# A change to a kernel

A Trainium2 kernel in raw Bass. Each change is traced through the code before it is run; then its result is given, and at the end why.

## The inputs

From the reference program:

~~~python
kernel_name = 'mk_dlrm_tower_d1_rec_r8_109c0c'
~~~

The reference program's inputs, by name, type and shape:

~~~text
dense_ctx: float32 [512, 16]
ids: int32 [512, 32]
tbl_0: float32 [125000, 64]
tbl_1: float32 [1250, 64]
tbl_2: float32 [1250, 64]
tbl_3: float32 [1000, 64]
tbl_4: float32 [1250, 64]
tbl_5: float32 [1000, 64]
tbl_6: float32 [125000, 64]
tbl_7: float32 [1000, 64]
tbl_8: float32 [125000, 64]
tbl_9: float32 [1000, 64]
tbl_10: float32 [1000, 64]
tbl_11: float32 [1000, 64]
tbl_12: float32 [1250, 64]
tbl_13: float32 [1250, 64]
tbl_14: float32 [1250, 64]
tbl_15: float32 [1250, 64]
tbl_16: float32 [12500, 64]
tbl_17: float32 [12500, 64]
tbl_18: float32 [1000, 64]
tbl_19: float32 [1000, 64]
tbl_20: float32 [1250, 64]
tbl_21: float32 [1250, 64]
tbl_22: float32 [12500, 64]
tbl_23: float32 [12500, 64]
tbl_24: float32 [1250, 64]
tbl_25: float32 [12500, 64]
tbl_26: float32 [1250, 64]
tbl_27: float32 [1000, 64]
tbl_28: float32 [1250, 64]
tbl_29: float32 [1000, 64]
tbl_30: float32 [1000, 64]
tbl_31: float32 [1000, 64]
W_top1: float32 [208, 512]
b_top1: float32 [512]
W_top2: float32 [512, 256]
b_top2: float32 [256]
W_top3: float32 [256, 1]
L0_rec_W1: float32 [128, 1024]
L0_rec_b1: float32 [128]
L0_rec_W2: float32 [128, 2048]
L0_rec_b2: float32 [128]
~~~

## The kernel

This version passes the check below.

~~~python
from contextlib import ExitStack
import concourse.bass as bass
from concourse import mybir
ALU = mybir.AluOpType
ACT = mybir.ActivationFunctionType
F32 = mybir.dt.float32
F32R = mybir.dt.float32r
I32 = mybir.dt.int32
P = 128
BANK = 512
B, F, D = 512, 32, 64
NC = 2
N = NC * BANK
UB = N // D
U = B // UB
Q = P // F
NG = UB // Q
T1 = 4
A_ARR, B_ARR = 2, F // Q
HG = 64 // A_ARR
T2 = A_ARR * B_ARR
HSTEP = Q
FAR = "far"
MULT1 = (0, 1, 2, FAR, 3)
PAIRS2 = T2 // 2
RING = 8
SPLIT = ((2, 3), (4, 5), (10, 11), (12, 13))
RESTS = (2, 3, 6, 7)
GRING = 2
ADDED = 5
ADD_K, ADD_N = 1, 1
MULT_ORDER = (0, 1, 2, 3, 4, 6, 7, 8, 9, 5, 10, 11, 12, 13, 14, 15)
AHEAD = 6
WHOLE = tuple(q for q in range(T2) if not any(q in group for group in SPLIT))
ORDER2 = WHOLE + tuple(q for group in SPLIT for q in group)
NW = len(WHOLE)
PLACE = {q: n for n, q in enumerate(ORDER2)}
BS = 2
GBS = 4
XF = F // 2
XC = P // (NC * XF)
XK = XC * XF
CTX = 16
N1, N2 = 512, 256
HEAD_LOADS = 6
HEAD_PARTS = (slice(0, B - 2 * UB), slice(B - 2 * UB, B))
def build(nc, ids, offs, table, w1a, w1b, w1x, minus, b1, w2, b2, wt1z1, wt1z2, bt1, wt2, bt2, wt3, ctxT, out):
    rows = nc.dram_tensor("rows", (U, 2 * F, N), F32, kind="Internal").ap()
    def field_rows(unit, first, step):
        return bass.AP(rows.tensor, (unit * 2 * F + first) * N, [[N, F], [step * N, Q], [1, N]])
    def side_src(unit, side, c):
        return bass.AP(rows.tensor, (unit * 2 * F + side * XF) * N + c * BANK, [[N, XF], [0, XC], [1, BANK]])
    def store_dst(unit, copy):
        return bass.AP(rows.tensor, (unit * 2 + copy) * F * N, [[NG * D, P], [1, NG * D]])
    ctx = ExitStack()
    with ctx:
        def sb(name, shape, dt=F32):
            return ctx.enter_context(nc.sbuf_tensor(name, shape, dt))
        def pb(name, shape):
            return ctx.enter_context(nc.psum_tensor(name, shape, F32))
        def sem(name):
            return ctx.enter_context(nc.semaphore(name))
        ids_sb = sb("ids_sb", [P, U * NG], I32)
        offs_sb = sb("offs_sb", [P, 1], I32)
        idx = sb("idx", [P, U * NG], I32)
        gathered = sb("gathered", [P, GBS, NG * D])
        same = sb("same", [P, N])
        roll = sb("roll", [P, BS, B_ARR, N])
        x_sides = sb("x_sides", [P, 2, BANK])
        xa = sb("xa", [P, A_ARR, N])
        x1 = sb("x1", [P, N])
        feat1 = sb("feat1", [P, T1, N])
        feat2 = sb("feat2", [P, RING, N])
        feat_x = sb("feat_x", [P, BANK])
        part_x = sb("part_x", [P, BANK], F32R)
        split_x = sb("split_x", [P, BANK], F32R)
        part = sb("part", [P, GRING, 2, N], F32R)
        rest = sb("rest", [P, GRING, 2, N], F32R)
        w1_sb = sb("w1_sb", [P, T1, P])
        w1b_sb = sb("w1b_sb", [P, T1, P])
        w1x_sb = sb("w1x_sb", [P, 2, P])
        w1x_sum = sb("w1x_sum", [P, P])
        w1x_part = sb("w1x_part", [P, P], F32R)
        w1x_split = sb("w1x_split", [P, P], F32R)
        minus_sb = sb("minus_sb", [P, 2])
        w2_sb = sb("w2_sb", [P, T2, P])
        w2_part = sb("w2_part", [P, T2 - NW, P], F32R)
        w2_rest = sb("w2_rest", [P, T2 - NW, P], F32R)
        b1_sb, b2_sb = sb("b1_sb", [P, 1]), sb("b2_sb", [P, 1])
        bt1_sb = sb("bt1_sb", [P, N1 // P])
        bt2_sb = sb("bt2_sb", [P, N2 // P])
        wt3_sb = sb("wt3_sb", [P, N2 // P])
        z1, z2 = sb("z1", [P, B]), sb("z2", [P, B])
        wt1z1_sb, wt1z2_sb = same[:, 0:N1], same[:, N1:2 * N1]
        wt2_sb = x_sides[:].rearrange("p s (k n) -> p (s k) n", n=N2)
        late = roll[:, U % BS]
        t1 = late[:, 0:2].rearrange("p a (n b) -> p (a n) b", b=B)
        t2 = late[:, 2].rearrange("p (n b) -> p n b", b=B)
        y_sb = x1[0:1, 0:B]
        x1_ps = pb("x1_ps", [P, 2, N])
        x2_ps = pb("x2_ps", [P, 2, N])
        head_ps = x1_ps[:].rearrange("p a (n b) -> p (a n) b", b=B)
        top2_ps = x2_ps[:, U % 2].rearrange("p (n b) -> p n b", b=B)
        y_ps = x2_ps[0:1, (U - 1) % 2, 0:B]
        s_ids, s_idx = sem("s_ids"), sem("s_idx")
        s_gather = [sem(f"s_gather{g}") for g in range(GBS)]
        s_store = [sem(f"s_store{g}") for g in range(GBS)]
        s_store_first = sem("s_store_first")
        s_w1, s_w2, s_bias, s_head, s_ctx = sem("s_w1"), sem("s_w2"), sem("s_bias"), sem("s_head"), sem("s_ctx")
        s_sides = sem("s_sides")
        s_same = sem("s_same")
        s_roll = [[sem(f"s_roll{s}_{j}") for j in range(B_ARR)] for s in range(BS)]
        s_xa = [sem(f"s_xa{i}") for i in range(A_ARR)]
        s_w1_ready, s_w2_part, s_w2_rest = sem("s_w1_ready"), sem("s_w2_part"), sem("s_w2_rest")
        s_pair1, s_far, s_pair2 = sem("s_pair1"), sem("s_far"), sem("s_pair2")
        s_part_x, s_split_x, s_part, s_rest = sem("s_part_x"), sem("s_split_x"), sem("s_part"), sem("s_rest")
        s_minus, s_added = sem("s_minus"), sem("s_added")
        s_mult1, s_mult2 = sem("s_mult1"), sem("s_mult2")
        s_x1, s_x2 = sem("s_x1"), sem("s_x2")
        s_top1, s_t1, s_top2, s_t2 = sem("s_top1"), sem("s_t1"), sem("s_top2"), sem("s_t2")
        s_y_ps, s_y, s_out = sem("s_y_ps"), sem("s_y"), sem("s_out")
        def stores(unit):
            return (unit // GBS + (unit % GBS > 0)) * 32
        def mult1(unit, tile):
            return unit * len(MULT1) + MULT1.index(tile) + 1
        def mult2(unit, q):
            return unit * T2 + MULT_ORDER.index(q) + 1
        def feat_free(unit, q):
            n = unit * T2 + q - RING
            return mult2(n // T2, n % T2) if n >= 0 else 0
        def pair2(unit, p):
            return unit * PAIRS2 + p + 1
        def group(unit, k):
            return unit * len(SPLIT) + k + 1
        block = ctx.enter_context(nc.Block())
        @block.gpsimd
        def _(pool):
            def gather(u):
                g = u % GBS
                if u == GBS:
                    pool.wait_ge(s_store_first, 32)
                elif u > GBS:
                    pool.wait_ge(s_store[g], stores(u - GBS))
                for n in range(NG):
                    pool.indirect_dma_start(
                        gathered[:, g, n * D:(n + 1) * D], None, table,
                        bass.IndirectOffsetOnAxis(ap=idx[:, u * NG + n:u * NG + n + 1], axis=0)).then_inc(s_gather[g], 16)
            def store(u):
                g = u % GBS
                pool.wait_ge(s_gather[g], (u // GBS + 1) * (16 * NG))
                for copy in range(2):
                    pool.dma_start(store_dst(u, copy), gathered[:, g]).then_inc(s_store[g], 16)
            pool.wait_ge(s_ids, 32)
            nc.gpsimd.tensor_tensor(idx[:], ids_sb[:], offs_sb[:].to_broadcast([P, U * NG]), ALU.add).then_inc(s_idx, 1)
            pool.wait_ge(s_idx, 1)
            def add_feat(u):
                pool.wait_ge(s_minus, u + 1)
                pool.dma_start(rest[:, ADD_K % GRING, ADD_N, :], feat2[:, ADDED % RING, :],
                               accum_op=ALU.add).then_inc(s_added, 16)
            gather(0)
            gather(1)
            for u in range(2, AHEAD):
                gather(u)
                store(u - 1)
            for u in range(U):
                if u + AHEAD < U:
                    gather(u + AHEAD)
                if u + AHEAD <= U:
                    store(u + AHEAD - 1)
                add_feat(u)
        @block.sync
        def _(sp):
            def stored(u):
                sp.wait_ge(s_store[u % GBS], stores(u))
            def load_same(u):
                sp.dma_start(same[:], field_rows(u, 0, 0)).then_inc(s_same, 16)
            def load_roll(u, j):
                if u >= BS:
                    sp.wait_ge(s_pair2, pair2(u - BS, (T2 - B_ARR + j) // 2))
                sp.dma_start(roll[:, u % BS, j, :], field_rows(u, Q * j, 1)).then_inc(s_roll[u % BS][j], 16)
            def load_sides(u):
                for side in range(2):
                    for c in range(NC):
                        sp.dma_start(x_sides[c * XK:(c + 1) * XK, side], side_src(u, side, c)).then_inc(s_sides, 16)
            def load_xa(u, i):
                if u >= 1:
                    sp.wait_ge(s_pair2, pair2(u - 1, ((i + 1) * B_ARR - 1) // 2))
                src = x1[i:i + (HG - 1) * HSTEP + 1:HSTEP]
                sp.dma_start(xa[:, i, :], src.unsqueeze(1).to_broadcast([HG, Q, N])).then_inc(s_xa[i], 16)
            def load_layer1(u):
                if u >= 1:
                    sp.wait_ge(s_pair1, u * 2)
                load_same(u)
                load_roll(u, 0)
                load_roll(u, 1)
                if u >= 1:
                    sp.wait_ge(s_far, u)
                load_sides(u)
                load_roll(u, 2)
                load_roll(u, 3)
            def load_layer2(u):
                for j in range(T1, B_ARR):
                    load_roll(u, j)
            sp.dma_start(ids_sb[:], ids).then_inc(s_ids, 16)
            sp.dma_start(offs_sb[:], offs).then_inc(s_ids, 16)
            sp.dma_start(w1_sb[:], w1a).then_inc(s_w1, 16)
            sp.dma_start(w1b_sb[:], w1b).then_inc(s_w1, 16)
            sp.dma_start(w1x_sb[:], w1x).then_inc(s_w1, 16)
            sp.dma_start(minus_sb[:], minus).then_inc(s_w1, 16)
            sp.dma_start(b1_sb[:], b1).then_inc(s_bias, 16)
            sp.dma_start(b2_sb[:], b2).then_inc(s_bias, 16)
            sp.dma_start(w2_sb[:], w2).then_inc(s_w2, 16)
            sp.wait_ge(s_gather[0], 16 * NG)
            for copy in range(2):
                sp.dma_start(store_dst(0, copy), gathered[:, 0]).then_inc(s_store_first, 16)
            sp.wait_ge(s_store_first, 32)
            load_layer1(0)
            stored(1)
            load_layer1(1)
            load_layer2(0)
            sp.wait_ge(s_x1, 1)
            for i in range(A_ARR):
                load_xa(0, i)
            load_layer2(1)
            for dst, src in ((bt1_sb, bt1), (bt2_sb, bt2), (wt3_sb, wt3)):
                sp.dma_start(dst[:], src).then_inc(s_head, 16)
            for t in range(U - 1):
                sp.wait_ge(s_x1, t + 2)
                load_xa(t + 1, 0)
                if t + 2 < U:
                    stored(t + 2)
                    load_layer1(t + 2)
                else:
                    sp.dma_start(z1[0:(CTX - 1) * HSTEP + 1:HSTEP], ctxT).then_inc(s_ctx, 16)
                    for dst, src in ((wt1z1_sb, wt1z1), (wt1z2_sb, wt1z2), (wt2_sb, wt2)):
                        sp.dma_start(dst, src).then_inc(s_head, 16)
                load_xa(t + 1, 1)
                if t + 2 < U:
                    load_layer2(t + 2)
            sp.wait_ge(s_y, 1)
            sp.dma_start(out.rearrange("b o -> o b"), y_sb).then_inc(s_out, 16)
            sp.wait_ge(s_out, 16)
        @block.vector
        def _(dve):
            def split_rows(dst, value, rounded, column):
                return nc.vector.scalar_tensor_tensor(dst, rounded.bitcast(F32), minus_sb[:, column:column + 1],
                                                      value, ALU.mult, ALU.add)
            def rolled(u, j):
                dve.wait_ge(s_roll[u % BS][j], (u // BS + 1) * 16)
            def products1(u, n):
                dve.wait_ge(s_same, (u + 1) * 16)
                for j in (2 * n, 2 * n + 1):
                    rolled(u, j)
                if u >= 1:
                    dve.wait_ge(s_mult1, mult1(u - 1, 2 * n + 1))
                tiles = slice(2 * n, 2 * n + 2)
                nc.vector.tensor_tensor(feat1[:, tiles], same[:].unsqueeze(1).to_broadcast([P, 2, N]),
                                        roll[:, u % BS, tiles], ALU.mult).then_inc(s_pair1, 1)
            def products_far(u):
                dve.wait_ge(s_sides, (u + 1) * (16 * 2 * NC))
                if u >= 1:
                    dve.wait_ge(s_split_x, u)
                nc.vector.tensor_tensor(feat_x[:], x_sides[:, 0], x_sides[:, 1], ALU.mult).then_inc(s_far, 1)
            def split_far(u):
                dve.wait_ge(s_part_x, u + 1)
                if u >= 1:
                    dve.wait_ge(s_mult1, mult1(u - 1, FAR))
                split_rows(split_x[:], feat_x[:], part_x[:], 1).then_inc(s_split_x, 1)
            def layer1(u):
                products1(u, 0)
                products_far(u)
                products1(u, 1)
                split_far(u)
            def form_rest(u, k):
                q = SPLIT[k][0]
                n = len(SPLIT[k]) - (k == ADD_K)
                slot = q % RING
                dve.wait_ge(s_part, group(u, k))
                nc.vector.tensor_tensor(rest[:, k % GRING, 0:n, :], feat2[:, slot:slot + n, :],
                                        part[:, k % GRING, 0:n, :].bitcast(F32), ALU.subtract).then_inc(s_rest, 1)
            def layer2(u):
                for p in range(PAIRS2):
                    q = 2 * p
                    i, j = divmod(q, B_ARR)
                    if j == 0:
                        dve.wait_ge(s_xa[i], (u + 1) * 16)
                    if i == 0 and j >= T1:
                        rolled(u, j)
                        rolled(u, j + 1)
                    past = max(feat_free(u, q), feat_free(u, q + 1))
                    if past > 0:
                        dve.wait_ge(s_mult2, past)
                    slot = q % RING
                    nc.vector.tensor_tensor(feat2[:, slot:slot + 2, :], xa[:, i, :].unsqueeze(1).to_broadcast([P, 2, N]),
                                            roll[:, u % BS, j:j + 2, :], ALU.mult).then_inc(s_pair2, 1)
                    for k, after in enumerate(RESTS):
                        if after == p:
                            form_rest(u, k)
            dve.wait_ge(s_w1, 64)
            nc.vector.tensor_tensor(w1_sb[:], w1_sb[:], w1b_sb[:], ALU.add).then_inc(s_w1_ready, 1)
            nc.vector.tensor_tensor(w1x_sum[:], w1x_sb[:, 0], w1x_sb[:, 1], ALU.add).then_inc(s_w1_ready, 1)
            dve.wait_ge(s_w1_ready, 2)
            nc.vector.tensor_copy(w1x_part[:], w1x_sum[:]).then_inc(s_w1_ready, 1)
            dve.wait_ge(s_w1_ready, 3)
            split_rows(w1x_split[:], w1x_sum[:], w1x_part[:], 0).then_inc(s_w1_ready, 1)
            dve.wait_ge(s_w2, 16)
            nc.vector.tensor_copy(w2_part[:], w2_sb[:, NW:]).then_inc(s_w2_part, 1)
            dve.wait_ge(s_w2_part, 1)
            nc.vector.tensor_tensor(w2_rest[:], w2_sb[:, NW:], w2_part[:].bitcast(F32), ALU.subtract).then_inc(s_w2_rest, 1)
            layer1(0)
            for t in range(U):
                if t + 1 < U:
                    layer1(t + 1)
                layer2(t)
            dve.wait_ge(s_y_ps, len(HEAD_PARTS))
            nc.vector.tensor_copy(y_sb, y_ps).then_inc(s_y, 1)
        @block.scalar
        def _(act):
            def round_far(u):
                act.wait_ge(s_far, u + 1)
                if u >= 1:
                    act.wait_ge(s_split_x, u)
                nc.scalar.activation(part_x[:], feat_x[:], ACT.Copy).then_inc(s_part_x, 1)
            def round_part(u, k):
                q, n = SPLIT[k][0], len(SPLIT[k])
                slot = q % RING
                act.wait_ge(s_pair2, pair2(u, q // 2))
                if k >= GRING:
                    act.wait_ge(s_mult2, mult2(u, SPLIT[k - GRING][-1]))
                elif u >= 1:
                    act.wait_ge(s_mult2, mult2(u - 1, SPLIT[k - GRING][-1]))
                nc.scalar.activation(part[:, k % GRING, 0:n, :], feat2[:, slot:slot + n, :], ACT.Copy).then_inc(s_part, 1)
            def negate(u):
                nc.scalar.activation(rest[:, ADD_K % GRING, ADD_N, :], feat2[:, ADDED % RING, :], ACT.Copy,
                                     scale=-1.0).then_inc(s_minus, 1)
            def drain1(u, samples):
                act.wait_ge(s_mult1, (u + 1) * len(MULT1))
                if u >= 1:
                    for i in range(A_ARR):
                        act.wait_ge(s_xa[i], u * 16)
                for b in samples:
                    cols = slice(b * D, (b + 1) * D)
                    last = nc.scalar.activation(x1[:, cols], x1_ps[:, u % 2, cols], ACT.Relu, bias=b1_sb[:],
                                                accum_out=z1[:, u * UB + b:u * UB + b + 1])
                if UB - 1 in samples:
                    last.then_inc(s_x1, 1)
            def drain2(u, samples):
                act.wait_ge(s_mult2, (u + 1) * T2)
                for b in samples:
                    cols = slice(b * D, (b + 1) * D)
                    last = nc.scalar.activation(x2_ps[:, u % 2, cols], x2_ps[:, u % 2, cols], ACT.Relu, bias=b2_sb[:],
                                                accum_out=z2[:, u * UB + b:u * UB + b + 1])
                if UB - 1 in samples:
                    last.then_inc(s_x2, 1)
            def relu_top1(h):
                cols = HEAD_PARTS[h]
                for n in range(N1 // P):
                    act.wait_ge(s_top1, h * (N1 // P) + n + 1)
                    nc.scalar.activation(t1[:, n, cols], head_ps[:, n, cols], ACT.Relu,
                                         bias=bt1_sb[:, n:n + 1]).then_inc(s_t1, 1)
            def relu_top2(h):
                cols = HEAD_PARTS[h]
                for n in range(N2 // P):
                    act.wait_ge(s_top2, h * (N2 // P) + n + 1)
                    nc.scalar.activation(t2[:, n, cols], top2_ps[:, n, cols], ACT.Relu,
                                         bias=bt2_sb[:, n:n + 1]).then_inc(s_t2, 1)
            first, second = range(UB // 2), range(UB // 2, UB)
            act.wait_ge(s_bias, 32)
            round_far(0)
            drain1(0, range(UB))
            for t in range(U - 1):
                round_far(t + 1)
                if t >= 1:
                    drain2(t - 1, first)
                round_part(t, 0)
                round_part(t, 1)
                negate(t)
                if t >= 1:
                    drain2(t - 1, second)
                drain1(t + 1, range(UB))
                round_part(t, 2)
                round_part(t, 3)
            act.wait_ge(s_head, 16 * HEAD_LOADS)
            drain2(U - 2, first)
            round_part(U - 1, 0)
            round_part(U - 1, 1)
            negate(U - 1)
            drain2(U - 2, second)
            round_part(U - 1, 2)
            round_part(U - 1, 3)
            relu_top1(0)
            drain2(U - 1, range(UB))
            relu_top2(0)
            relu_top1(1)
            relu_top2(1)
        @block.tensor
        def _(pe):
            def chunks(ps, w, x, start, stop):
                for c in range(NC):
                    last = nc.tensor.matmul(ps[:, c * BANK:(c + 1) * BANK], w, x[:, c * BANK:(c + 1) * BANK],
                                            start=start, stop=stop)
                return last
            def chunks_far(ps, start, stop):
                for c in range(NC):
                    held = slice(c * XK, (c + 1) * XK)
                    last = nc.tensor.matmul(ps[:, c * BANK:(c + 1) * BANK], w1x_split[held], split_x[held],
                                            start=start, stop=stop)
                return last
            def layer1(u):
                ps = x1_ps[:, u % 2]
                if u >= 2:
                    pe.wait_ge(s_x1, u - 1)
                for n, tile in enumerate(MULT1):
                    start, stop = n == 0, n == len(MULT1) - 1
                    if tile == FAR:
                        pe.wait_ge(s_split_x, u + 1)
                        chunks_far(ps, start, stop).then_inc(s_mult1, 1)
                    else:
                        pe.wait_ge(s_pair1, u * 2 + tile // 2 + 1)
                        chunks(ps, w1_sb[:, tile, :], feat1[:, tile, :], start, stop).then_inc(s_mult1, 1)
            def layer2(u):
                ps = x2_ps[:, u % 2]
                if u >= 2:
                    pe.wait_ge(s_x2, u - 1)
                for q in MULT_ORDER:
                    if q == ADDED:
                        pe.wait_ge(s_added, 16 * (u + 1))
                        chunks(ps, w2_part[:, PLACE[q] - NW, :], rest[:, ADD_K % GRING, ADD_N, :],
                               False, False).then_inc(s_mult2, 1)
                    for k, tiles in enumerate(SPLIT):
                        if q != tiles[0]:
                            continue
                        pe.wait_ge(s_part, group(u, k))
                        for n, g in enumerate(tiles):
                            chunks(ps, w2_part[:, PLACE[g] - NW, :], part[:, k % GRING, n, :], g == 0, False)
                            chunks(ps, w2_rest[:, PLACE[g] - NW, :], part[:, k % GRING, n, :], False, False)
                        pe.wait_ge(s_rest, group(u, k))
                        for n, g in enumerate(tiles):
                            if g != ADDED:
                                chunks(ps, w2_part[:, PLACE[g] - NW, :], rest[:, k % GRING, n, :],
                                       False, g == T2 - 1).then_inc(s_mult2, 1)
                    if q in WHOLE:
                        pe.wait_ge(s_pair2, pair2(u, q // 2))
                        chunks(ps, w2_sb[:, PLACE[q], :], feat2[:, q % RING, :], q == 0, q == T2 - 1).then_inc(s_mult2, 1)
            def top1(h, units):
                cols = HEAD_PARTS[h]
                pe.wait_ge(s_x2, units)
                for n in range(N1 // P):
                    w = slice(n * P, (n + 1) * P)
                    nc.tensor.matmul(head_ps[:, n, cols], wt1z1_sb[:, w], z1[:, cols], start=True, stop=False)
                    nc.tensor.matmul(head_ps[:, n, cols], wt1z2_sb[:, w], z2[:, cols],
                                     start=False, stop=True).then_inc(s_top1, 1)
            def top2(h):
                cols = HEAD_PARTS[h]
                for n in range(N2 // P):
                    for k in range(N1 // P):
                        if n == 0:
                            pe.wait_ge(s_t1, h * (N1 // P) + k + 1)
                        last = nc.tensor.matmul(top2_ps[:, n, cols], wt2_sb[:, k, n * P:(n + 1) * P],
                                                t1[:, k, cols], start=k == 0, stop=k == N1 // P - 1)
                    last.then_inc(s_top2, 1)
            def top3(h):
                cols = HEAD_PARTS[h]
                for k in range(N2 // P):
                    pe.wait_ge(s_t2, h * (N2 // P) + k + 1)
                    last = nc.tensor.matmul(y_ps[:, cols], wt3_sb[:, k:k + 1], t2[:, k, cols],
                                            start=k == 0, stop=k == N2 // P - 1)
                last.then_inc(s_y_ps, 1)
            pe.wait_ge(s_w1_ready, 4)
            layer1(0)
            layer1(1)
            pe.wait_ge(s_w2_rest, 1)
            for t in range(U - 1):
                if t >= 1:
                    layer1(t + 1)
                layer2(t)
            pe.wait_ge(s_head, 16 * HEAD_LOADS)
            pe.wait_ge(s_ctx, 16)
            pe.wait_ge(s_x1, U)
            top1(0, U - 2)
            layer2(U - 1)
            top2(0)
            top1(1, U)
            top3(0)
            top2(1)
            top3(1)
def kernel(**inputs):
    import numpy as np
    import concourse.bacc as bacc
    from concourse.bass_utils import run_bass_kernel_spmd
    x = {k: np.ascontiguousarray(v) for k, v in inputs.items()}
    tables = [x[f"tbl_{f}"] for f in range(F)]
    starts = np.cumsum([0] + [t.shape[0] for t in tables[:-1]]).astype(np.int32)
    f = np.arange(F)
    hidden = (np.arange(HG) * HSTEP + np.arange(A_ARR)[:, None]).reshape(-1)
    others = np.setdiff1d(np.arange(P), hidden)
    order = np.empty(P, np.int64)
    order[hidden], order[others] = np.arange(64), np.arange(64, P)
    w1 = x["L0_rec_W1"].reshape(P, F, F)[order]
    own = np.repeat(f, Q)
    shift = np.tile(np.arange(Q), F)[:, None] + Q * np.arange(B_ARR)
    to = (own[:, None] + shift) % F
    w1a = w1[:, own[:, None], to[:, :T1]].transpose(1, 2, 0)
    w1b = w1[:, to[:, :T1], own[:, None]].transpose(1, 2, 0).copy()
    w1b[::Q, 0] = 0.0
    near, far = f[:XF], f[XF:]
    w1x = np.stack([w1[:, near, far].T, w1[:, far, near].T], axis=1)
    copy = np.arange(P) % XC
    row = np.repeat(np.arange(HG), Q)[:, None, None] + HG * np.arange(A_ARR)[:, None]
    w2 = x["L0_rec_W2"].reshape(P, 64, F)[:, row, to[:, None, :]].transpose(1, 2, 3, 0).reshape(P, T2, P)
    top1 = x["W_top1"]
    direct = order >= 64
    wt1z1 = np.zeros((P, N1), top1.dtype)
    wt1z1[direct] = top1[order[direct] - 64]
    wt1z1[0:(CTX - 1) * HSTEP + 1:HSTEP] = top1[64 + P:]
    arrays = {
        "ids": x["ids"].reshape(U, Q, NG, F).transpose(3, 1, 0, 2).reshape(P, U * NG),
        "offs": np.repeat(starts, Q).reshape(P, 1),
        "table": np.concatenate(tables, axis=0),
        "w1a": w1a, "w1b": w1b, "w1x": np.tile(np.repeat(w1x, XC, axis=0), (NC, 1, 1)),
        "minus": np.stack([np.where(copy % 2 == 1, -1.0, 0.0), np.where(copy >= 2, -1.0, 0.0)], axis=1).astype(np.float32),
        "b1": x["L0_rec_b1"][order].reshape(P, 1),
        "w2": w2[:, list(ORDER2)], "b2": x["L0_rec_b2"].reshape(P, 1),
        "wt1z1": wt1z1, "wt1z2": top1[64:64 + P],
        "bt1": x["b_top1"].reshape(N1 // P, P).T,
        "wt2": x["W_top2"].reshape(N1 // P, P, N2).transpose(1, 0, 2),
        "bt2": x["b_top2"].reshape(N2 // P, P).T,
        "wt3": x["W_top3"].reshape(N2 // P, P).T,
        "ctxT": x["dense_ctx"].T,
    }
    nc = bacc.Bacc("TRN2", target_bir_lowering=False, num_devices=1)
    feed, aps = {}, []
    for name, a in arrays.items():
        a = np.ascontiguousarray(a)
        feed["in_" + name] = a
        aps.append(nc.dram_tensor("in_" + name, a.shape, mybir.dt.from_np(a.dtype), kind="ExternalInput").ap())
    aps.append(nc.dram_tensor("out_y", (B, 1), F32, kind="ExternalOutput").ap())
    build(nc, *aps)
    return run_bass_kernel_spmd(nc, [feed], core_ids=[0]).results[0]["out_y"]
~~~

## The check

Each version is built for the chip and then run in the instruction-level simulator with its race detector on. The run must end, and the outputs must be finite and agree with the reference within bounds. A version can fail by a data race, a semaphore race, a deadlock, NaN or inf, wrong values, a read of memory that it has not written, or a refusal by the build. The simulator fills memory that was never written with NaN and refuses most reads of bytes that still belong to an earlier tile.

## Change 1, to the kernel above

~~~diff
--- before.py
+++ after.py
@@ -27,8 +27,8 @@
 SPLIT = ((2, 3), (4, 5), (10, 11), (12, 13))
 RESTS = (2, 3, 6, 7)
 GRING = 2
-ADDED = 5
-ADD_K, ADD_N = 1, 1
+POOLED = 5
+POOL_K, POOL_N = 1, 1
 MULT_ORDER = (0, 1, 2, 3, 4, 6, 7, 8, 9, 5, 10, 11, 12, 13, 14, 15)
 AHEAD = 6
 WHOLE = tuple(q for q in range(T2) if not any(q in group for group in SPLIT))
@@ -97,11 +97,12 @@
         t1 = late[:, 0:2].rearrange("p a (n b) -> p (a n) b", b=B)
         t2 = late[:, 2].rearrange("p (n b) -> p n b", b=B)
         y_sb = x1[0:1, 0:B]
-        x1_ps = pb("x1_ps", [P, 2, N])
-        x2_ps = pb("x2_ps", [P, 2, N])
-        head_ps = x1_ps[:].rearrange("p a (n b) -> p (a n) b", b=B)
-        top2_ps = x2_ps[:, U % 2].rearrange("p (n b) -> p n b", b=B)
-        y_ps = x2_ps[0:1, (U - 1) % 2, 0:B]
+        x1_ps = pb("x1_ps", [P, N])
+        x2_ps = pb("x2_ps", [P, N])
+        xa_ps = pb("xa_ps", [P, A_ARR, N])
+        head_ps = xa_ps[:].rearrange("p a (n b) -> p (a n) b", b=B)
+        top2_ps = x1_ps[:].rearrange("p (n b) -> p n b", b=B)
+        y_ps = x2_ps[0:1, 0:B]
         s_ids, s_idx = sem("s_ids"), sem("s_idx")
         s_gather = [sem(f"s_gather{g}") for g in range(GBS)]
         s_store = [sem(f"s_store{g}") for g in range(GBS)]
@@ -114,7 +115,8 @@
         s_w1_ready, s_w2_part, s_w2_rest = sem("s_w1_ready"), sem("s_w2_part"), sem("s_w2_rest")
         s_pair1, s_far, s_pair2 = sem("s_pair1"), sem("s_far"), sem("s_pair2")
         s_part_x, s_split_x, s_part, s_rest = sem("s_part_x"), sem("s_split_x"), sem("s_part"), sem("s_rest")
-        s_minus, s_added = sem("s_minus"), sem("s_added")
+        s_rest_pool = sem("s_rest_pool")
+        s_xa_ps = [sem(f"s_xa_ps{i}") for i in range(A_ARR)]
         s_mult1, s_mult2 = sem("s_mult1"), sem("s_mult2")
         s_x1, s_x2 = sem("s_x1"), sem("s_x2")
         s_top1, s_t1, s_top2, s_t2 = sem("s_top1"), sem("s_t1"), sem("s_top2"), sem("s_t2")
@@ -130,6 +132,8 @@
             return mult2(n // T2, n % T2) if n >= 0 else 0
         def pair2(unit, p):
             return unit * PAIRS2 + p + 1
+        def half2(unit, i):
+            return pair2(unit, ((i + 1) * B_ARR - 1) // 2)
         def group(unit, k):
             return unit * len(SPLIT) + k + 1
         block = ctx.enter_context(nc.Block())
@@ -153,10 +157,10 @@
             pool.wait_ge(s_ids, 32)
             nc.gpsimd.tensor_tensor(idx[:], ids_sb[:], offs_sb[:].to_broadcast([P, U * NG]), ALU.add).then_inc(s_idx, 1)
             pool.wait_ge(s_idx, 1)
-            def add_feat(u):
-                pool.wait_ge(s_minus, u + 1)
-                pool.dma_start(rest[:, ADD_K % GRING, ADD_N, :], feat2[:, ADDED % RING, :],
-                               accum_op=ALU.add).then_inc(s_added, 16)
+            def form_rest(u):
+                pool.wait_ge(s_part, group(u, POOL_K))
+                nc.gpsimd.tensor_tensor(rest[:, POOL_K % GRING, POOL_N, :], feat2[:, POOLED % RING, :],
+                                        part[:, POOL_K % GRING, POOL_N, :].bitcast(F32), ALU.subtract).then_inc(s_rest_pool, 1)
             gather(0)
             gather(1)
             for u in range(2, AHEAD):
@@ -167,7 +171,7 @@
                     gather(u + AHEAD)
                 if u + AHEAD <= U:
                     store(u + AHEAD - 1)
-                add_feat(u)
+                form_rest(u)
         @block.sync
         def _(sp):
             def stored(u):
@@ -184,7 +188,7 @@
                         sp.dma_start(x_sides[c * XK:(c + 1) * XK, side], side_src(u, side, c)).then_inc(s_sides, 16)
             def load_xa(u, i):
                 if u >= 1:
-                    sp.wait_ge(s_pair2, pair2(u - 1, ((i + 1) * B_ARR - 1) // 2))
+                    sp.wait_ge(s_xa_ps[i], u)
                 src = x1[i:i + (HG - 1) * HSTEP + 1:HSTEP]
                 sp.dma_start(xa[:, i, :], src.unsqueeze(1).to_broadcast([HG, Q, N])).then_inc(s_xa[i], 16)
             def load_layer1(u):
@@ -273,7 +277,7 @@
                 split_far(u)
             def form_rest(u, k):
                 q = SPLIT[k][0]
-                n = len(SPLIT[k]) - (k == ADD_K)
+                n = len(SPLIT[k]) - (k == POOL_K)
                 slot = q % RING
                 dve.wait_ge(s_part, group(u, k))
                 nc.vector.tensor_tensor(rest[:, k % GRING, 0:n, :], feat2[:, slot:slot + n, :],
@@ -283,7 +287,7 @@
                     q = 2 * p
                     i, j = divmod(q, B_ARR)
                     if j == 0:
-                        dve.wait_ge(s_xa[i], (u + 1) * 16)
+                        dve.wait_ge(s_xa_ps[i], u + 1)
                     if i == 0 and j >= T1:
                         rolled(u, j)
                         rolled(u, j + 1)
@@ -291,7 +295,7 @@
                     if past > 0:
                         dve.wait_ge(s_mult2, past)
                     slot = q % RING
-                    nc.vector.tensor_tensor(feat2[:, slot:slot + 2, :], xa[:, i, :].unsqueeze(1).to_broadcast([P, 2, N]),
+                    nc.vector.tensor_tensor(feat2[:, slot:slot + 2, :], xa_ps[:, i].unsqueeze(1).to_broadcast([P, 2, N]),
                                             roll[:, u % BS, j:j + 2, :], ALU.mult).then_inc(s_pair2, 1)
                     for k, after in enumerate(RESTS):
                         if after == p:
@@ -330,9 +334,11 @@
                 elif u >= 1:
                     act.wait_ge(s_mult2, mult2(u - 1, SPLIT[k - GRING][-1]))
                 nc.scalar.activation(part[:, k % GRING, 0:n, :], feat2[:, slot:slot + n, :], ACT.Copy).then_inc(s_part, 1)
-            def negate(u):
-                nc.scalar.activation(rest[:, ADD_K % GRING, ADD_N, :], feat2[:, ADDED % RING, :], ACT.Copy,
-                                     scale=-1.0).then_inc(s_minus, 1)
+            def copy_xa(u, i):
+                act.wait_ge(s_xa[i], (u + 1) * 16)
+                if u >= 1:
+                    act.wait_ge(s_pair2, half2(u - 1, i))
+                nc.scalar.activation(xa_ps[:, i], xa[:, i], ACT.Copy).then_inc(s_xa_ps[i], 1)
             def drain1(u, samples):
                 act.wait_ge(s_mult1, (u + 1) * len(MULT1))
                 if u >= 1:
@@ -340,7 +346,7 @@
                         act.wait_ge(s_xa[i], u * 16)
                 for b in samples:
                     cols = slice(b * D, (b + 1) * D)
-                    last = nc.scalar.activation(x1[:, cols], x1_ps[:, u % 2, cols], ACT.Relu, bias=b1_sb[:],
+                    last = nc.scalar.activation(x1[:, cols], x1_ps[:, cols], ACT.Relu, bias=b1_sb[:],
                                                 accum_out=z1[:, u * UB + b:u * UB + b + 1])
                 if UB - 1 in samples:
                     last.then_inc(s_x1, 1)
@@ -348,7 +354,7 @@
                 act.wait_ge(s_mult2, (u + 1) * T2)
                 for b in samples:
                     cols = slice(b * D, (b + 1) * D)
-                    last = nc.scalar.activation(x2_ps[:, u % 2, cols], x2_ps[:, u % 2, cols], ACT.Relu, bias=b2_sb[:],
+                    last = nc.scalar.activation(x2_ps[:, cols], x2_ps[:, cols], ACT.Relu, bias=b2_sb[:],
                                                 accum_out=z2[:, u * UB + b:u * UB + b + 1])
                 if UB - 1 in samples:
                     last.then_inc(s_x2, 1)
@@ -364,34 +370,30 @@
                     act.wait_ge(s_top2, h * (N2 // P) + n + 1)
                     nc.scalar.activation(t2[:, n, cols], top2_ps[:, n, cols], ACT.Relu,
                                          bias=bt2_sb[:, n:n + 1]).then_inc(s_t2, 1)
-            first, second = range(UB // 2), range(UB // 2, UB)
             act.wait_ge(s_bias, 32)
             round_far(0)
             drain1(0, range(UB))
+            copy_xa(0, 0)
             for t in range(U - 1):
                 round_far(t + 1)
                 if t >= 1:
-                    drain2(t - 1, first)
+                    drain2(t - 1, range(UB))
+                copy_xa(t, 1)
                 round_part(t, 0)
                 round_part(t, 1)
-                negate(t)
-                if t >= 1:
-                    drain2(t - 1, second)
                 drain1(t + 1, range(UB))
                 round_part(t, 2)
+                copy_xa(t + 1, 0)
                 round_part(t, 3)
             act.wait_ge(s_head, 16 * HEAD_LOADS)
-            drain2(U - 2, first)
-            round_part(U - 1, 0)
-            round_part(U - 1, 1)
-            negate(U - 1)
-            drain2(U - 2, second)
-            round_part(U - 1, 2)
-            round_part(U - 1, 3)
+            drain2(U - 2, range(UB))
+            copy_xa(U - 1, 1)
+            for k in range(len(SPLIT)):
+                round_part(U - 1, k)
+            drain2(U - 1, range(UB))
             relu_top1(0)
-            drain2(U - 1, range(UB))
+            relu_top1(1)
             relu_top2(0)
-            relu_top1(1)
             relu_top2(1)
         @block.tensor
         def _(pe):
@@ -407,9 +409,9 @@
                                             start=start, stop=stop)
                 return last
             def layer1(u):
-                ps = x1_ps[:, u % 2]
-                if u >= 2:
-                    pe.wait_ge(s_x1, u - 1)
+                ps = x1_ps
+                if u >= 1:
+                    pe.wait_ge(s_x1, u)
                 for n, tile in enumerate(MULT1):
                     start, stop = n == 0, n == len(MULT1) - 1
                     if tile == FAR:
@@ -419,13 +421,13 @@
                         pe.wait_ge(s_pair1, u * 2 + tile // 2 + 1)
                         chunks(ps, w1_sb[:, tile, :], feat1[:, tile, :], start, stop).then_inc(s_mult1, 1)
             def layer2(u):
-                ps = x2_ps[:, u % 2]
-                if u >= 2:
-                    pe.wait_ge(s_x2, u - 1)
+                ps = x2_ps
+                if u >= 1:
+                    pe.wait_ge(s_x2, u)
                 for q in MULT_ORDER:
-                    if q == ADDED:
-                        pe.wait_ge(s_added, 16 * (u + 1))
-                        chunks(ps, w2_part[:, PLACE[q] - NW, :], rest[:, ADD_K % GRING, ADD_N, :],
+                    if q == POOLED:
+                        pe.wait_ge(s_rest_pool, u + 1)
+                        chunks(ps, w2_part[:, PLACE[q] - NW, :], rest[:, POOL_K % GRING, POOL_N, :],
                                False, False).then_inc(s_mult2, 1)
                     for k, tiles in enumerate(SPLIT):
                         if q != tiles[0]:
@@ -436,7 +438,7 @@
                             chunks(ps, w2_rest[:, PLACE[g] - NW, :], part[:, k % GRING, n, :], False, False)
                         pe.wait_ge(s_rest, group(u, k))
                         for n, g in enumerate(tiles):
-                            if g != ADDED:
+                            if g != POOLED:
                                 chunks(ps, w2_part[:, PLACE[g] - NW, :], rest[:, k % GRING, n, :],
                                        False, g == T2 - 1).then_inc(s_mult2, 1)
                     if q in WHOLE:
@@ -447,12 +449,16 @@
                 pe.wait_ge(s_x2, units)
                 for n in range(N1 // P):
                     w = slice(n * P, (n + 1) * P)
+                    if h:
+                        pe.wait_ge(s_t1, n + 1)
                     nc.tensor.matmul(head_ps[:, n, cols], wt1z1_sb[:, w], z1[:, cols], start=True, stop=False)
                     nc.tensor.matmul(head_ps[:, n, cols], wt1z2_sb[:, w], z2[:, cols],
                                      start=False, stop=True).then_inc(s_top1, 1)
             def top2(h):
                 cols = HEAD_PARTS[h]
                 for n in range(N2 // P):
+                    if h:
+                        pe.wait_ge(s_t2, n + 1)
                     for k in range(N1 // P):
                         if n == 0:
                             pe.wait_ge(s_t1, h * (N1 // P) + k + 1)
@@ -470,19 +476,19 @@
             layer1(0)
             layer1(1)
             pe.wait_ge(s_w2_rest, 1)
-            for t in range(U - 1):
-                if t >= 1:
+            for t in range(U):
+                if 1 <= t < U - 1:
                     layer1(t + 1)
                 layer2(t)
             pe.wait_ge(s_head, 16 * HEAD_LOADS)
             pe.wait_ge(s_ctx, 16)
             pe.wait_ge(s_x1, U)
+            pe.wait_ge(s_pair2, half2(U - 1, 1))
             top1(0, U - 2)
-            layer2(U - 1)
+            top1(1, U)
             top2(0)
-            top1(1, U)
+            top2(1)
             top3(0)
-            top2(1)
             top3(1)
 def kernel(**inputs):
     import numpy as np
~~~

### Trace

1. The hunks in order.
   - Constants: `ADDED/ADD_K/ADD_N` become `POOLED/POOL_K/POOL_N`, same values 5, 1, 1.
   - PSUM: `x1_ps` and `x2_ps` shrink to [P, N], `xa_ps` [P, 2, N] is new, and `head_ps`, `top2_ps`, `y_ps` move.
   - Semaphores: `s_minus`, `s_added` go; `s_rest_pool` and two `s_xa_ps` come. Helper `half2` is new.
   - Pool: the accumulate DMA becomes a subtract in `form_rest`.
   - SP: `load_xa` waits on `s_xa_ps`.
   - DVE: waits `s_xa_ps` and reads `xa_ps`.
   - ACT: `negate` becomes `copy_xa`, drains use one buffer, order changes.
   - PE: waits for single buffers, rest wait, head waits and head order.

2. Constants: N=1024, UB=16, U=32, Q=4, A_ARR=2, B_ARR=8, T2=16, PAIRS2=8. PSUM bytes per partition: 4096 + 4096 + 8192 = 16384, exactly eight 2 KiB banks. `xa_ps` row 0 and row 1 take two whole banks each. SBUF is unchanged. The semaphore count rises by one net, to several dozen.

3. Operand legality. `copy_xa` writes fp32 to PSUM from ACT, a 4-byte dtype. The DVE product has one PSUM input (`xa_ps`) and one SBUF input (`roll`); the Trainium skill's PSUM page limits VectorE to one tensor input from PSUM, and that holds. The Pool subtract uses `rest`, `feat2`, `part`, all SBUF, so GpSimd never touches PSUM. Its F32R output has the same form as the DVE output to `rest`; the Trainium skill does not say anything about an F32R output on Pool, which stays a small build risk. All operands start at partition 0. `ps = x1_ps` is indexed with `[:, c*BANK:...]`, which a handle accepts as in `x1_ps[:, cols]`.

4. Pool form_rest, inputs. `pool.wait_ge(s_part, group(u, POOL_K))` is 2 at u=0, 6 at u=1, 126 at u=31. ACT increments that after `round_part(u,1)`, which waited `pair2(u,2)`, when DVE had written slots 4 and 5. So both inputs are written.

5. Is `rest[:,1,1]` still being read when Pool writes it? The former contents belong to tile 13 of unit u-1. `round_part(u,1)` waits `mult2(u-1, 13)`, so PE has read it and DVE's write of it is older. In the other direction DVE `form_rest(u,3)` waits `group(u,3)`, behind `round_part(u,3)`, which waits `mult2(u,5)` = 16u+10. Position 9 of MULT_ORDER is tile 5, whose matmul waited `s_rest_pool`. This covers `part[1]` and `rest[1]`. Slot 5 of feat2 is overwritten by tile 13 after `feat_free(u,13)` = mult2(u,5). All three close.

6. The count of `s_mult2` in layer2: 0, 1, then 2 and 3 in the group, 4 alone, 6, 7, 8, 9, 5, then 10, 11, 12, 13, 14, 15. That is 16 in exactly MULT_ORDER. `start` is at q=0 and `stop` at q=15.

7. xa buffers. SP writes `xa[i]` for unit u after `s_xa_ps[i] >= u`, that is after copy_xa(u-1,i) has read it. ACT copies after `s_xa[i] >= 16(u+1)` and `half2(u-1,i)`: pair2(u-1,3) for i=0, pair2(u-1,7) for i=1. Those are the last DVE readers of each half. DVE at j=0 waits `s_xa_ps[i] >= u+1`, on p=0 and p=4. Could ACT write one half while DVE reads the other? Yes, but those are separate banks, so no bank conflict arises. The removed pair2 wait in `load_xa` guarded only `xa`; every `load_roll` has its own pair2 wait.

8. x1 in SBUF: `drain1(u)` still waits `s_xa[i] >= 16u` before overwriting, and the loads wait `s_x1`. The PSUM side: PE `layer1(u)` waits `s_x1 >= u`, so drain1(u-1) is complete; `layer2(u)` waits `s_x2 >= u`, so drain2(u-1) is complete. The increments are on the last activation of a strict FIFO engine. No PE/ACT overlap in a bank.

9. Deadlock, first trips. PE layer1(0), then layer1(1) waits s_x1 >= 1. ACT round_far(0) and drain1(0) give it. copy_xa(0,0) needs SP load_xa(0,0), which stands behind load_layer1(1) (s_pair1 >= 2, s_far >= 1, both from DVE layer1(0)) and load_layer2(0), which has no waits. These do not need ACT's later work. DVE layer1(1) needs mult1(0,·), present. round_far(1), copy_xa(0,1), round_part(0,0) on p=1, round_part(0,1) on p=2 all proceed.

10. Middle trip, t=10. round_far(11) needs DVE layer1(11), whose loads came in SP trip 9 after load_xa(10,0). drain2(9) needs PE layer2(9), whose last rest came from round_part(9,3), earlier in ACT order. copy_xa(10,1) needs load_xa(10,1): SP is behind load_layer1(11), with pair2(9,4) and pair2(9,5), both older. drain1(11) needs PE layer1(11), which precedes layer2(10) and waits s_x1 >= 11, given. round_part(10,2) needs pair2(10,5) and mult2(10,3); PE layer2(10) waits s_x2 >= 10, given by drain2(9).

11. Does copy_xa(11,0), placed before round_part(10,3), block? It needs load_xa(11,0), behind SP load_layer2(11), which waits pair2(9,7); then s_x1 >= 12 from drain1(11), and s_xa_ps[0] >= 11 from copy_xa(10,0). half2(10,0) is p=3. None depends on round_part(10,3). No cycle.

12. Last trip. ACT waits s_head >= 96: three loads early, three in SP trip 30 after s_x1 >= 32 and load_xa(31,0), whose wait s_xa_ps[0] >= 31 is met in trip 29. Then drain2(30), copy_xa(31,1), four round_parts, drain2(31). PE layer2(31) waits s_x2 >= 31, given. PE loop `1 <= t < U - 1` issues layer1(2) to layer1(31).

13. Pool progress: gather(u+6) waits on store(u+2), already issued; store(u+5) precedes form_rest(u). SP in trip t needs store t+2, ahead of Pool's stall.

14. Head. `head_ps` overlays xa_ps: PE waits `half2(31,1)` = 256, DVE's last read, which follows ACT's last copy. top1(0) reads columns 0:480, units 0 to 29; s_x2 >= 30 suffices. top1(1) waits s_x2 >= 32 and `s_t1 >= n+1`, so ACT has finished reading bank n. ACT reaches relu_top1(0) after drain2(31), which waits s_mult2 >= 512; layer2(31) precedes it on PE. t1 and t2 overlay roll slot 0, last used by unit 30, finished by then.

15. `top2_ps` overlays x1_ps, free after s_x1 >= 32. top2(1) waits `s_t2 >= n+1` for bank n, from relu_top2(0), which itself needs only top2(0) and the preceding relu_top1(1); top1(1) precedes both on PE. `y_ps` uses the first bank of x2_ps after s_x2 >= 32, and no ACT access remains. Both top3 parts use disjoint columns with closed groups. y_sb in x1 is written after all load_xa reads, through s_xa, s_xa_ps, s_pair2 and the head chain.

16. Values: the ACT copy keeps fp32, and the subtract is feat minus part, as in DVE. No surviving line names `negate`, `first` or `second`.

17. Weighing: no fault found. The riskiest new access is ACT rewriting `xa_ps` under DVE readers, closed by `act.wait_ge(s_pair2, half2(u - 1, i))`. The remaining doubt is Pool's F32R output at build time. The forecast is a pass.

Verdict before the run: it passes the check (chance of passing: 87 in 100).

### Result

The version passed the check. It also gave the right result on a Trainium2 chip.

## Why change 1 passed

A near version failed with a data race:

~~~text
PsumBankConflict: PSUM bank conflict (core 0): PE WRITE(xa_ps) and the earlier Activation READ(xa_ps) both use PSUM bank 4, partitions 0-31, and nothing orders them: the earlier instruction is Activation instruction #1249 and engine PE is only synchronized with Activation instructions through #1248.
Prior Instruction I-4857 : ACT Activation wait:S[s_top1]>=1 out=[dt.float32@roll_set:[[16384, 128], [1, 480]]] in=[dt.float32@xa_ps_set:[[2048, 128], [1, 480]], dt.float32@bt1_sb_set:[[4, 128], [1, 1]], 1, 0] func=ActivationFunctionType.Relu  update:S[s_t1]++1
[cut]
~~~

From that version to this one:

~~~diff
--- before.py
+++ after.py
@@ -450,4 +450,6 @@
                 for n in range(N1 // P):
                     w = slice(n * P, (n + 1) * P)
+                    if h:
+                        pe.wait_ge(s_t1, n + 1)
                     nc.tensor.matmul(head_ps[:, n, cols], wt1z1_sb[:, w], z1[:, cols], start=True, stop=False)
                     nc.tensor.matmul(head_ps[:, n, cols], wt1z2_sb[:, w], z2[:, cols],
@@ -456,4 +458,6 @@
                 cols = HEAD_PARTS[h]
                 for n in range(N2 // P):
+                    if h:
+                        pe.wait_ge(s_t2, n + 1)
                     for k in range(N1 // P):
                         if n == 0:
~~~

The easiest place to break is the head. It is split, as it was before the change, in two parts that share banks: `top1(1)` writes `xa_ps` columns 480:512 while `relu_top1(0)` may still read columns 0:480 of the same bank. The near version's message names this pair: PE's write against Activation #1249, with input `xa_ps` [1, 480], bank 4. That is the first bank of `xa_ps`, after 8192 bytes of `x1_ps` and `x2_ps`. PE was synchronized only through #1248, because `s_x2` reaching 32 covers `drain2(31)`, and `relu_top1(0)` now comes after that drain.

`pe.wait_ge(s_t1, n + 1)` closes it. The n-th activation of `relu_top1(0)` raises `s_t1` to n+1, so each bank is read before PE rewrites it. `pe.wait_ge(s_t2, n + 1)` does the same for `top2(1)` against `relu_top2(0)`; no message shows that pair, and that conflict alone was not run.

The kernel before the change needed neither wait. There `relu_top1(0)` preceded `drain2(U - 1, ...)`, so `s_x2` covered it, and `relu_top2(0)` preceded `relu_top1(1)`, whose `s_t1` increments `top2(1)` awaits.

The deciding rule is in the message and in the Trainium skill's PSUM page: two engines must be ordered per bank and quadrant, even at disjoint columns. The page makes an unordered overlap a hardware error, so the near version would risk one on a chip; it was not run there.

The trace in hindsight. The forecast was right. Steps 14 and 15 decided it: they tie `s_t1 >= n+1` and `s_t2 >= n+1` to ACT having finished each bank, and step 15 also checks that the new wait makes no cycle. Step 16 has one false statement: "No surviving line names `negate`, `first` or `second`"; `first` survives as a parameter of `field_rows`, while the deleted ranges are indeed unused. Step 7's "every `load_roll` has its own pair2 wait" holds only from unit 2 on (`if u >= BS`); units 0 and 1 fill fresh slots and need no wait, so its conclusion stands. The final step ranks the `xa_ps` rewrite as riskiest, whereas the near run failed at the head's shared banks, which it did not single out. The doubt about Pool's F32R output, left open in steps 3 and 17, is settled: the build accepted it and the chip's result was right.

To carry over. When a change reorders one engine's reads of a PSUM bank that another engine refills in parts, recheck which semaphore now covers each read, because disjoint columns of one bank and quadrant still conflict.
